# A change to a kernel

A Trainium2 kernel in Tile. Each change is traced through the code before it is run; then its result is given, and at the end why.

## The inputs

From the reference program:

~~~python
kernel_name = 'mk_seq_postln_d2_jaxref_r4_9bc4da'
~~~

The reference program's inputs, by name, type and shape:

~~~text
L0_attn_data: float32 [4, 1024, 1024]
L0_attn_weight: float32 [1024, 1024]
L0_attn_mask: int32 [1024, 1024]
L0_ffn_weight: float32 [1024, 1024]
L0_ffn_bias: float32 [1024]
L0_ffn_lora_A: float32 [3, 16, 1024]
L0_ffn_lora_B: float32 [3, 1024, 16]
L0_ffn_lora_start_indices: int32 [4]
L1_attn_Win: float32 [128, 1024]
L1_attn_bin: float32 [128]
L1_attn_ln1_w: float32 [4, 128]
L1_attn_ln1_b: float32 [4, 128]
L1_attn_phz_re: float32 [4, 128]
L1_attn_phz_im: float32 [4, 128]
L1_attn_lc_re: float32 [4, 128]
L1_attn_lc_im: float32 [4, 128]
L1_attn_sc_lin: float32 [4, 128]
L1_attn_ln2_w: float32 [4, 128]
L1_attn_ln2_b: float32 [4, 128]
L1_attn_W1: float32 [4, 512, 128]
L1_attn_b1: float32 [4, 512]
L1_attn_W2: float32 [4, 128, 512]
L1_attn_b2: float32 [4, 128]
L1_attn_lnl_w: float32 [128]
L1_attn_lnl_b: float32 [128]
L1_attn_Wout: float32 [1024, 128]
L1_attn_bout: float32 [1024]
L1_ffn_W: float32 [1024, 1024]
L1_ffn_b: float32 [1024]
L1_ffn_A: float32 [8, 16, 1024]
L1_ffn_B: float32 [8, 1024, 16]
L1_ffn_router_W: float32 [8, 1024]
L1_ffn_router_b: float32 [8]
~~~

## The kernel

This version passes the check below.

~~~python
from contextlib import ExitStack
from functools import partial
import concourse.bass as bass
import concourse.tile as tile
from concourse import mybir
from concourse._compat import with_exitstack
from concourse.bass import ds
from concourse.masks import make_identity
F32 = mybir.dt.float32
I32 = mybir.dt.int32
AF = mybir.ActivationFunctionType
ALU = mybir.AluOpType
AX = mybir.AxisListType
PSUM = bass.MemoryType.PSUM
P = 128
NB = 4
S = 1024
D = 1024
NT = NB * S // P
TB = S // P
KC = D // P
HF = 512
BLK = 32
N_LORA, R0 = 3, 16
N_EXP, R1 = 8, 16
LORA_SCALE0 = 1.0
LORA_SCALE1 = 2.0
Q_START, Q_STOP = 179, S - 1
DEPTH, DIM, DFF = 4, 128, 512
FC = DFF // P
EPS = 1e-5
U = 512
NU = NB * S // U
HU = U // 2
LAYER = 13
_NAMES = ["ln1_w", "ln1_b", "phz_re", "phz_im", "lc_re", "lc_im", "sc_lin", "ln2_w", "ln2_b", "b2"]
COL = {n: i * DEPTH for i, n in enumerate(_NAMES)}
COL["b1"] = len(_NAMES) * DEPTH
COL["bin"] = COL["b1"] + DEPTH * FC
COL["lnl_w"] = COL["bin"] + 1
COL["lnl_b"] = COL["bin"] + 2
NCOL = COL["bin"] + 3
@with_exitstack
def block_kernel(
    ctx: ExitStack,
    tc: tile.TileContext,
    x_d: bass.AP,
    xT_d: bass.AP,
    w0_d: bass.AP,
    mask_d: bass.AP,
    w1_d: bass.AP,
    bias1_d: bass.AP,
    a1_d: bass.AP,
    b1_d: bass.AP,
    start_d: bass.AP,
    win_d: bass.AP,
    par_d: bass.AP,
    mw1_d: bass.AP,
    mw2_d: bass.AP,
    wout_d: bass.AP,
    bout_d: bass.AP,
    w3_d: bass.AP,
    bias3_d: bass.AP,
    a3_d: bass.AP,
    b3_d: bass.AP,
    rw_d: bass.AP,
    rb_d: bass.AP,
    out_d: bass.AP,
):
    nc = tc.nc
    V, A, G, T = nc.vector, nc.scalar, nc.gpsimd, nc.tensor
    NR0 = N_LORA * R0
    NR1 = N_EXP * R1
    const = ctx.enter_context(tc.tile_pool(name="const", bufs=1))
    small = ctx.enter_context(tc.tile_pool(name="small", bufs=2))
    sb = ctx.enter_context(tc.tile_pool(name="sb", bufs=1))
    def dram(name, shape):
        return tc.dram_tile(shape, F32, name=name)
    a1_s = dram("a1_s", [KC, P, D])
    a3_s = dram("a3_s", [KC, P, D])
    a0q_s = dram("a0q_s", [7, 2, P, 4, HU])
    a1q_s = [dram(f"a1q{b}_s", [7, 2, P, 4, HU]) for b in range(NB)]
    a3q_s = [dram(f"a3q{b}_s", [7, P, 4, HF]) for b in range(NB)]
    lo_s = [dram(f"lo{i}_s", [P, D]) for i in range(4)]
    win_s = dram("win_s", [P, KC, DIM])
    wout_s = dram("wout_s", [P, D])
    bias3_s = dram("bias3_s", [1, D])
    mw_s = [dram(f"mw{l}_s", [P, 2 * DFF]) for l in range(DEPTH)]
    ct_s = [dram(f"ct{l}_s", [P, S]) for l in range(DEPTH)]
    sn_s = [dram(f"sn{l}_s", [P, S]) for l in range(DEPTH)]
    x2_s = [[dram(f"x2_{g}_{i}_s", [P, 2, 4, HU]) for i in range(2)] for g in range(NU)]
    x3_s = [dram(f"x3_{g}_s", [P, 2, 2, 2, 4, P]) for g in range(NU)]
    blocks = const.tile([P, P], F32, name="blocks")
    G.memset(blocks, 0.0)
    for i in range(P // BLK):
        G.memset(blocks[ds(i * BLK, BLK), ds(i * BLK, BLK)], 1.0)
    ident = const.tile([P, P], F32, name="ident")
    make_identity(nc, ident)
    ones = const.tile([P, P], F32, name="ones")
    G.memset(ones, 1.0)
    cen = const.tile([P, P], F32, name="cen")
    V.tensor_scalar(cen, ident, -1.0 / DIM, None, ALU.add)
    avg_d = const.tile([P, 32], F32, name="avg_d")
    G.memset(avg_d, 1.0 / D)
    avg_c = const.tile([P, 32], F32, name="avg_c")
    G.memset(avg_c, 1.0 / DIM)
    eps = const.tile([P, 1], F32, name="eps")
    G.memset(eps, EPS)
    par = const.tile([P, NCOL], F32, name="par")
    nc.sync.dma_start(par, par_d)
    def col(name, i=0):
        return par[:, COL[name] + i : COL[name] + i + 1]
    def cols(name, n=DEPTH):
        return par[:, COL[name] : COL[name] + n]
    rad = const.tile([P, DEPTH], F32, name="rad")
    g1i = const.tile([P, DEPTH], F32, name="g1i")
    g2i = const.tile([P, DEPTH], F32, name="g2i")
    b1c = const.tile([P, DEPTH * FC], F32, name="b1c")
    b2c = const.tile([P, DEPTH], F32, name="b2c")
    binc = const.tile([P, 1], F32, name="binc")
    bias1c = const.tile([P, KC], F32, name="bias1c")
    boutc = const.tile([P, KC], F32, name="boutc")
    csc = const.tile([P, DEPTH, P], F32, name="csc")
    sel = const.tile([P, NB], F32, name="sel")
    own = const.tile([P, N_EXP], F32, name="own")
    rw = const.tile([P, KC, N_EXP], F32, name="rw")
    rb = const.tile([P, N_EXP], F32, name="rb")
    def big(name, shape, tag, bufs):
        return sb.tile(shape, F32, name=name, tag=tag, bufs=bufs)
    def half_tile(name):
        return big(name, [P, U], "act", 8)
    def k8(name, shape):
        return big(name, shape, "k8", 8)
    def whole(name, shape):
        return big(name, shape, "whole", 2)
    def pair(name):
        return big(name, [P, 2, D], "pair", 2)
    def block(name, shape):
        return big(name, shape, "blk", 5)
    def c4(name):
        return big(name, [P, D], "c4", 3)
    stp = ctx.enter_context(tc.tile_pool(name="ps_st", bufs=1, space=PSUM))
    mmp = ctx.enter_context(tc.tile_pool(name="ps_mm", bufs=4, space=PSUM))
    pcp = ctx.enter_context(tc.tile_pool(name="ps_pc", bufs=2, space=PSUM))
    stats = stp.tile([P, 2, HU], F32, name="stats")
    def stat(tag, n):
        return stats[:, ("sd", "sc").index(tag), :n]
    accp = ctx.enter_context(tc.tile_pool(name="ps_acc", bufs=1, space=PSUM))
    def bank():
        return mmp.tile([P, U], F32, name="mm", tag="mm")
    def spot(name):
        return pcp.tile([P, U], F32, name=name, tag="pc")
    def centre_rows(w, n, out=None):
        out = w if out is None else out
        rs = small.tile([P, 1], F32, name="crow", tag="crow", bufs=4)
        k = w.shape[0]
        A.activation(w, w, AF.Identity, accum_out=rs[:k])
        V.tensor_scalar(rs[:k], rs[:k], 1.0 / n, None, ALU.mult)
        V.tensor_scalar(out, w, rs[:k], None, ALU.subtract)
    def rstd_rows(sums, n, avg, tag):
        seg = n // 4
        ps = stat(tag, S // 4)
        for j in range(4):
            T.matmul(
                ps[ds(32 * j, 32), :seg], lhsT=avg, rhs=sums[:, ds(j * seg, seg)],
                start=True, stop=True, tile_position=(0, 32 * j),
            )
        sd = small.tile([P, S // 4], F32, name="sd", tag=tag, bufs=1)
        A.activation(sd[:, :seg], ps[:, :seg], AF.Sqrt, bias=eps)
        V.reciprocal(sd[:, :seg], sd[:, :seg])
        return sd, seg
    def spread(dst, sd, seg):
        for j in range(4):
            G.partition_broadcast(
                dst[:, ds(j * seg, seg)], sd[32 * j : 32 * j + 1, :seg], channels=P
            )
    mark = [None]
    def prep_lora(a_d, b_d, ka, kb, n):
        at = c4("at_raw")
        a = at[:, : KC * n].rearrange("p (c n) -> p c n", n=n)
        nc.sync.dma_start(a, a_d)
        aT = c4("aT")
        for g in range(2):
            tp = spot("aTp")
            for c in range(4):
                T.transpose(tp[:n, ds(c * P, P)], a[:, 4 * g + c, :], ident)
            A.copy(aT[:n, ds(g * HF, HF)], tp[:n, :])
        G.dma_start(lo_s[ka][:n, :], aT[:n, :])
        b = c4("b_raw")
        nc.sync.dma_start(b[:n, :], b_d)
        centre_rows(b[:n, :], D)
        G.dma_start(lo_s[kb][:n, :], b[:n, :])
    prep_lora(a1_d, b1_d, 0, 1, NR0)
    starts = small.tile([P, 4], I32, name="starts", bufs=1)
    nc.sync.dma_start(starts, start_d.partition_broadcast(P))
    startf = small.tile([P, 4], F32, name="startf", bufs=1)
    V.tensor_copy(startf, starts)
    need = small.tile([P, 1], F32, name="need", bufs=1)
    G.memset(need, 2.0)
    for row, n in ((R0, 1), (2 * R0, 2), (64, 0), (64 + R0, 1), (64 + 2 * R0, 2)):
        G.affine_select(
            out=need, in_=need, compare_op=ALU.is_ge, fill=2.0 + n,
            base=row - 1, pattern=[[0, 1]], channel_multiplier=-1,
        )
    for b in range(NB):
        le = small.tile([P, 4], F32, name="le")
        V.tensor_scalar(le, startf, float(b), None, ALU.is_le)
        cnt = small.tile([P, 1], F32, name="cnt")
        V.tensor_reduce(cnt, le, AX.X, ALU.add)
        V.tensor_scalar(
            sel[:, b : b + 1], cnt, need, LORA_SCALE0, ALU.is_equal, ALU.mult
        )
    braw = small.tile([2 * KC, P], F32, name="braw", bufs=1)
    nc.sync.dma_start(braw[:KC, :], bias1_d.rearrange("o (c p) -> (o c) p", p=P))
    nc.sync.dma_start(braw[KC:, :], bout_d.rearrange("o (c p) -> (o c) p", p=P))
    btp = stat("sd", 2 * KC)
    T.transpose(btp, braw, ident[: 2 * KC, : 2 * KC])
    bcol = small.tile([P, 2 * KC], F32, name="bcol", bufs=1)
    V.tensor_copy(bcol, btp)
    def centre_cols(dst, src):
        tot = stat("sd", KC)
        T.matmul(tot, lhsT=ones, rhs=src, start=True, stop=True)
        m = small.tile([P, 1], F32, name="mcol")
        V.tensor_reduce(m, tot, AX.X, ALU.add)
        V.tensor_scalar(m, m, 1.0 / D, None, ALU.mult)
        V.tensor_scalar(dst, src, m, None, ALU.subtract)
    centre_cols(bias1c, bcol[:, :KC])
    SLOTS0 = (0, 5, 4, 1, 6, 2, 3)
    SLOTS1 = (0, 5, 4, 1, 3, 2, 6)
    def left_sums(lo, hi, out, e):
        s1, s2, s3, s4 = out
        e.tensor_tensor(s1, lo[1], hi[1], ALU.add)
        e.tensor_tensor(s2, s1, lo[0], ALU.subtract)
        e.tensor_tensor(s3, lo[0], lo[1], ALU.subtract)
        e.tensor_tensor(s4, hi[0], s2, ALU.subtract)
    def right_sums(lo, hi, out, e):
        t1, t2, t3, t4 = out
        e.tensor_tensor(t1, lo[1], lo[0], ALU.subtract)
        e.tensor_tensor(t2, hi[1], t1, ALU.subtract)
        e.tensor_tensor(t3, hi[1], lo[1], ALU.subtract)
        e.tensor_tensor(t4, hi[0], t2, ALU.subtract)
    def halves(w):
        return [w[:, ds(j * HF, HF)] for j in range(2)]
    def store_operands(q, c, w, s1, s2, s4, dma):
        def put_slot(k, t):
            if len(q.shape) == 5:
                dma(q[k, :, :, c, :].rearrange("o p n -> p o n"),
                    t.rearrange("p (o n) -> p o n", n=HU))
            else:
                dma(q[k, :, c, :], t)
        x, y = halves(w[:, 0, :]), halves(w[:, 1, :])
        for k, t in enumerate((x[0], x[1], y[0], y[1], s1, s2, s4)):
            put_slot(k, t)
    def x_tiles():
        return [k8("xT", [P, U // P, 4, P]) for _ in range(2)]
    xT = x_tiles()
    w0 = [None] * KC
    w0p = []
    first = [bank() for _ in range(4)] + [spot("mm") for _ in range(2)]
    def first_x(c):
        return xT[c // 4][:, :, c % 4, :]
    for n, c in enumerate((0, 4, 1, 5, 2, 6, 3, 7)):
        tag, bufs = (("blk", 5), ("h", 2), ("blk", 5), ("blk", 5))[n % 4]
        mk = sb.tile([P, D], I32, name="mk", tag=tag, bufs=bufs)
        nc.sync.dma_start(mk, mask_d[ds(c * P, P), :])
        if c < 4:
            w0p.append(k8("w0", [P, 2, D]))
        w = w0[c] = w0p[c % 4][:, c // 4, :]
        nc.sync.dma_start(w, w0_d[ds(c * P, P), :])
        nc.sync.dma_start(
            first_x(c), xT_d[ds(0, U // P), :, c, :].rearrange("t p n -> p t n")
        )
        rows = small.tile([P, D // BLK], F32, name="rows", tag="rows")
        V.tensor_reduce(rows, mk.rearrange("p (n j) -> p n j", j=BLK), AX.X, ALU.add)
        sums = stat(("sd", "sc")[n % 2], D // BLK)
        T.matmul(sums, lhsT=blocks, rhs=rows, start=True, stop=True)
        keep = small.tile([P, D // BLK, 1], F32, name="keep", tag="keep")
        V.tensor_scalar(keep.rearrange("p n j -> p (n j)"), sums, 0.0, None, ALU.is_gt)
        w3d = w.rearrange("p (n j) -> p n j", j=BLK)
        V.tensor_tensor(w3d, w3d, keep.to_broadcast([P, D // BLK, BLK]), ALU.mult)
        V.tensor_tensor(w[:, ds(c * P, P)], w[:, ds(c * P, P)], ident, ALU.add)
        centre_rows(w, D)
        for o in range(6):
            T.matmul(
                first[o].rearrange("p (t n) -> p t n", n=P), lhsT=w[:, ds(o * P, P)],
                rhs=first_x(c), start=(n == 0), stop=(n == KC - 1),
            )
    last_pe = [None]
    def in_turn(ins):
        if last_pe[0] is not None:
            tc.add_manual_dep(
                ins.ins, last_pe[0].ins.name,
                mybir.DependencyInfo(
                    mybir.DependencyClass.NoSync, mybir.DependencyReason.DATA
                ),
                reason="dense order",
            )
        last_pe[0] = ins
    def product(ps, lhs, rhs, n):
        for c in range(n):
            ins = T.matmul(ps, lhsT=lhs(c), rhs=rhs(c), start=(c == 0), stop=(c == n - 1))
            if c == 0:
                in_turn(ins)
        return ps
    plan = {}
    taken = {}
    clock = [12]
    def put(at, *pieces):
        plan.setdefault(at, []).extend(pieces)
    def put_in(lo, hi, pieces):
        n, most = len(pieces), 0
        while True:
            free = [k for k in range(lo, hi + 1) for _ in range(most + 1 - taken.get(k, 0))]
            if len(free) >= n:
                break
            most += 1
        for i, piece in enumerate(pieces):
            k = free[i * len(free) // n]
            taken[k] = taken.get(k, 0) + 1
            put(k, piece)
    def tick():
        for piece in plan.pop(clock[0], ()):
            piece()
        clock[0] += 1
    def square_in(z, bias, ssum, start):
        s3 = ssum.rearrange("p (t n) -> p t n", n=HU)
        kw = {} if bias is None else dict(bias=bias)
        if start:
            A.activation(s3, z, AF.Square, **kw)
        else:
            sq = big("sq", [P, U], "sq", 2)
            A.activation(sq.rearrange("p (t n) -> p t n", n=HU), z, AF.Square, **kw)
            V.tensor_tensor(ssum, ssum, sq, ALU.add)
    def norm_rows(ssum):
        rs = big("rs", [P, U], "rs", 2)
        sd, seg = rstd_rows(ssum, U, avg_d, "sd")
        spread(rs, sd, seg)
        return rs
    def z_tiles():
        return [k8("z1", [P, 2, 4, HU]) for _ in range(2)]
    def t_tiles(shape):
        return [k8("tt", [P, 2] + shape) for _ in range(2)]
    def moving(z, t):
        return (z[0][0], t[0][1], t[0][0], t[1][0], z[1][1], z[1][0], t[1][1])
    def t_out(t, cs=None):
        o = [t[0][:, 0], t[0][:, 1], t[1][:, 0], t[1][:, 1]]
        return o if cs is None else [a[:, cs, :] for a in o]
    def project(q, ops, z, after):
        for p in range(2):
            cs = ds(2 * p, 2)
            c11, c12 = z[0][:, 0, cs, :], z[0][:, 1, cs, :]
            c21, c22 = z[1][:, 0, cs, :], z[1][:, 1, cs, :]
            for i in range(7):
                w = block("wq", [P, 4, HU])
                nc.sync.dma_start(w, q[SLOTS0[i], p])
                ps = bank().rearrange("p (o n) -> p o n", n=HU)
                for o in range(2):
                    product(ps[:, o, :], lambda c: w[:, c, ds(o * P, P)], ops[i], 4)
                if i == 0:
                    A.copy(c11, ps)
                elif i == 1:
                    V.tensor_tensor(c21, ps, c11, ALU.add)
                elif i == 2:
                    V.tensor_tensor(c12, ps, c21, ALU.add)
                elif i == 3:
                    V.tensor_tensor(c22, ps, c12, ALU.add)
                    V.tensor_tensor(c21, ps, c21, ALU.add)
                elif i == 4:
                    V.tensor_tensor(c12, ps, c12, ALU.add)
                elif i == 5:
                    V.tensor_tensor(c11, ps, c11, ALU.add)
                    after(p, 0)
                else:
                    V.tensor_tensor(c21, ps, c21, ALU.add)
                    after(p, 1)
                tick()
    def load_x(g):
        x = x_tiles()
        for j in range(2):
            mark[0] = nc.sync.dma_start(
                x[j],
                xT_d[ds(g * (U // P), U // P), :, ds(4 * j, 4), :].rearrange("t p c n -> p t c n"),
            )
        quarter = [[x[j][:, ds(2 * h, 2)] for h in range(2)] for j in range(2)]
        t = t_tiles([2, 4, P])
        right_sums(quarter[0], quarter[1], t_out(t), G)
        return [
            (lambda a: lambda c: a[:, :, c, :])(a) for a in moving(quarter, [[k[:, 0], k[:, 1]] for k in t])
        ]
    def mixed(z, t):
        q = [[z[j][:, h] for h in range(2)] for j in range(2)]
        return [
            (lambda a: lambda c: a[:, c, :])(a) for a in moving(q, [[k[:, 0], k[:, 1]] for k in t])
        ]
    def stage0(ops):
        ssum, z, t = big("ssum", [P, U], "ssum", 2), z_tiles(), t_tiles([4, HU])
        def after(p, j):
            cs = ds(2 * p, 2)
            for c in range(2 * p, 2 * p + 2):
                square_in(z[j][:, :, c, :], None, ssum, p == 0 and j == 0 and c == 0)
            if j:
                right_sums(
                    [z[0][:, h, cs, :] for h in range(2)], [z[1][:, h, cs, :] for h in range(2)],
                    t_out(t, cs), (G, V)[p],
                )
        project(a0q_s, ops, z, after)
        return mixed(z, t), norm_rows(ssum)
    def finish_ln(z, ssum, bias):
        rs = norm_rows(ssum)
        for c in range(KC):
            r = rs if len(z[c].shape) == 2 else rs.rearrange("p (t n) -> p t n", n=HU)
            V.scalar_tensor_tensor(z[c], z[c], bias[:, c : c + 1], r, ALU.add, ALU.mult)
    def stage1(g, ops, rs, q):
        ssum = big("ssum", [P, U], "ssum", 2)
        z = [whole("z2", [P, 2, 4, HU]) for _ in range(2)]
        r4 = rs.rearrange("p (t o n) -> p t o n", o=1, n=HU).to_broadcast([P, 2, 2, HU])
        def after(p, j):
            y = z[j][:, :, ds(2 * p, 2), :]
            V.tensor_tensor(y, y, r4, ALU.mult)
            for c in range(2 * p, 2 * p + 2):
                k = 4 * j + c
                square_in(z[j][:, :, c, :], bias1c[:, k : k + 1], ssum, k == 0)
        project(q, ops, z, after)
        chunks = [z[c // 4][:, :, c % 4, :] for c in range(KC)]
        finish_ln(chunks, ssum, bias1c)
        for j in range(2):
            nc.sync.dma_start(x2_s[g][j], z[j])
        def into():
            if g % 2 == 0:
                hs[g // 2] = big("h", [P, S], "h", 2)
            win = c4("win")
            nc.sync.dma_start(win, win_s.rearrange("p c n -> p (c n)"))
            ps = spot("hp")
            product(
                ps.rearrange("p (t n) -> p t n", n=HU),
                lambda c: win[:, ds(c * DIM, DIM)], lambda c: chunks[c], KC,
            )
            A.activation(hs[g // 2][:, ds((g % 2) * U, U)], ps, AF.Identity, bias=binc)
        return into
    def leave(g):
        st, z = {}, []
        def piece(o):
            if o == 0:
                st["w"] = c4("wout")
                nc.sync.dma_start(st["w"], wout_s)
                st["sum"] = big("ssum", [P, U], "ssum", 2)
            y = half_tile("x3")
            nc.sync.dma_start(
                y.rearrange("p (t n) -> p t n", n=HU), x2_s[g][o // 4][:, :, o % 4, :]
            )
            ps = product(
                spot("mo"), lambda _: st["w"][:, ds(o * P, P)],
                lambda _: hs[g // 2][:, ds((g % 2) * U, U)], 1,
            )
            V.tensor_tensor(y, ps, y, ALU.add)
            square_in(
                y.rearrange("p (t n) -> p t n", n=HU), boutc[:, o : o + 1], st["sum"], o == 0
            )
            z.append(y)
            if o == KC - 1:
                done()
        def done():
            finish_ln(z, st["sum"], boutc)
            if g % 2 == 0:
                qs[g // 2] = small.tile([P, 2, KC], F32, name="qs", tag="qs")
            lo, hi = ((Q_START, U), (0, Q_STOP - U))[g % 2]
            for c in range(KC):
                for i in range(2):
                    nc.sync.dma_start(
                        x3_s[g][:, i, c // 4, :, c % 4, :],
                        z[c][:, ds(i * HU, HU)].rearrange("p (m n) -> p m n", n=P),
                    )
                junk = big("sq", [P, U], "sq", 2)
                A.activation(
                    junk[:, lo:hi], z[c][:, lo:hi], AF.Identity,
                    accum_out=qs[g // 2][:, g % 2, c : c + 1],
                )
        return [partial(piece, o) for o in range(KC)]
    def route(qs):
        q = small.tile([P, KC], F32, name="q", tag="q")
        V.tensor_tensor(q, qs[:, 0, :], qs[:, 1, :], ALU.add)
        V.tensor_scalar(q, q, 1.0 / (Q_STOP - Q_START), None, ALU.mult)
        lg = stat("sd", N_EXP)
        for c in range(KC):
            qr = small.tile([P, P], F32, name="qr", tag="qr")
            V.tensor_scalar(qr, ones, q[:, c : c + 1], None, ALU.mult)
            T.matmul(lg, lhsT=qr, rhs=rw[:, c, :], start=(c == 0), stop=(c == KC - 1))
        e = small.tile([P, N_EXP], F32, name="e", tag="e")
        V.tensor_tensor(e, lg, rb, ALU.add)
        mx = small.tile([P, 1], F32, name="mx", tag="mx")
        V.tensor_reduce(mx, e, AX.X, ALU.max)
        V.tensor_scalar(e, e, mx, None, ALU.subtract)
        A.activation(e, e, AF.Exp)
        tot = small.tile([P, 1], F32, name="tot", tag="tot")
        V.tensor_reduce(tot, e, AX.X, ALU.add)
        V.reciprocal(tot, tot)
        V.tensor_tensor(e, e, own, ALU.mult)
        mine = small.tile([P, 1], F32, name="mine", tag="mine")
        V.tensor_reduce(mine, e, AX.X, ALU.add)
        g = small.tile([P, 1], F32, name="gate", tag="gate")
        V.tensor_scalar(g, mine, tot, LORA_SCALE1, ALU.mult, ALU.mult)
        return g
    def stage3(g, wq, bias3):
        for i in range(2):
            x = [block("x3", [P, 2, 4, P]) for _ in range(2)]
            for j in range(2):
                nc.sync.dma_start(x[j], x3_s[g][:, i, j])
            s12, s4 = (block("s", [P, 2, 4, P]) for _ in range(2))
            left_sums(
                [x[0][:, m] for m in range(2)], [x[1][:, m] for m in range(2)],
                (s12[:, 0], s12[:, 1], x[0][:, 1], s4[:, 0]), G,
            )
            ops = (
                x[0][:, 0], s12[:, 1], s12[:, 0], x[0][:, 1], s4[:, 0], x[1][:, 0], x[1][:, 1]
            )
            z = whole("z4", [P, 2, D])
            (c11, c12), (c21, c22) = (halves(z[:, m, :]) for m in range(2))
            bl, br = halves(bias3)
            st = small.tile([P, 2, 2], F32, name="st4", tag="st4", bufs=4)
            def squares(m, n):
                sq = big("sq", [P, U], "sq", 2)
                A.activation(
                    sq, z[:, m, ds(n * HF, HF)], AF.Square, accum_out=st[:, m, n : n + 1]
                )
            for k in range(7):
                ps = product(bank(), lambda c: ops[k][:, c, :], lambda c: wq[k][:, c, :], 4)
                if k == 0:
                    V.tensor_tensor(c11, ps, bl, ALU.add)
                    V.tensor_tensor(c12, ps, br, ALU.add)
                elif k == 1:
                    V.tensor_tensor(c21, ps, c12, ALU.add)
                elif k == 2:
                    V.tensor_tensor(c12, ps, c21, ALU.add)
                    G.tensor_tensor(c21, c21, bl, ALU.add)
                    G.tensor_tensor(c21, c21, br, ALU.subtract)
                elif k == 3:
                    V.tensor_tensor(c22, ps, c12, ALU.add)
                    squares(1, 1)
                    V.tensor_tensor(c21, ps, c21, ALU.add)
                elif k == 4:
                    V.tensor_tensor(c12, ps, c12, ALU.add)
                    squares(0, 1)
                elif k == 5:
                    V.tensor_tensor(c11, ps, c11, ALU.add)
                    squares(0, 0)
                else:
                    V.tensor_tensor(c21, ps, c21, ALU.add)
                    squares(1, 0)
                tick()
            for m in range(2):
                r = small.tile([P, 1], F32, name="r4", tag="r4", bufs=4)
                V.tensor_scalar(st[:, m, 1:2], st[:, m, 1:2], 1.0 / D, EPS, ALU.mult, ALU.add)
                A.activation(r, st[:, m, 0:1], AF.Sqrt, bias=st[:, m, 1:2], scale=1.0 / D)
                V.reciprocal(r, r)
                V.tensor_scalar(z[:, m, :], z[:, m, :], r, None, ALU.mult)
                nc.sync.dma_start(out_d[ds(g * U + (2 * i + m) * P, P), :], z[:, m, :])
    def merge(w_of, ka, kb, n, gate, sums, q, dma):
        st = {}
        at = (0, 64) if n <= 64 else (0, 0)
        def start():
            st["a"], st["b"] = aT, b = c4("aT"), c4("b")
            for k in sorted(set(at)):
                nc.sync.dma_start(aT[ds(k, n), :], lo_s[ka][:n, :])
                nc.sync.dma_start(b[ds(k, n), :], lo_s[kb][:n, :])
                V.tensor_scalar(b[ds(k, n), :], b[ds(k, n), :], gate(k), None, ALU.mult)
        def add(c, i, js):
            if "a" not in st:
                start()
            if c not in st:
                st[c] = w_of(c)
            for j in js:
                k = at[j]
                ps = product(
                    spot("mg"), lambda _: st["a"][ds(k, n), ds((4 * i + c) * P, P)],
                    lambda _: st["b"][ds(k, n), ds(j * HF, HF)], 1,
                )
                w = st[c][:, i, ds(j * HF, HF)]
                V.tensor_tensor(w, w, ps, ALU.add)
            if i and 1 in js:
                w = st[c]
                s1, s2, s4 = (half_tile("s") for _ in range(3))
                x = halves(w[:, 0, :])
                sums(x, halves(w[:, 1, :]), (s1, s2, x[1], s4), V)
                store_operands(q, c, w, s1, s2, s4, dma)
        if n <= 64:
            return [partial(add, c, i, (0, 1)) for c in range(4) for i in range(2)]
        return [partial(add, c, i, (j,)) for c in range(4) for i in range(2) for j in range(2)]
    def reload(src, c):
        w = pair("w")
        for i in range(2):
            nc.sync.dma_start(w[:, i, :], src[4 * i + c])
        return w
    def channel_rs(h):
        sq = big("csq", [P, S], "t", 2)
        A.activation(sq, h, AF.Square)
        sd, seg = rstd_rows(sq, S, avg_c, "sc")
        rs = big("crs", [P, S], "t", 2)
        spread(rs, sd, seg)
        return rs
    def sequence(b, at):
        st = {}
        def first(l):
            st["ct"], st["sn"] = ct, sn = big("ct", [P, S], "ct", 1), big("sn", [P, S], "sn", 1)
            nc.sync.dma_start(ct, ct_s[l])
            nc.sync.dma_start(sn, sn_s[l])
            st["mw"] = big("mw", [P, 2 * DFF], "mw", 1)
            nc.sync.dma_start(st["mw"], mw_s[l])
            y = channel_rs(hs[b])
            V.tensor_tensor(y, hs[b], y, ALU.mult)
            A.activation(y, y, AF.Silu, bias=col("ln1_b", l), scale=col("ln1_w", l))
            st["u"] = u = big("u", [P, S], "t", 2)
            decay = rad[:, l : l + 1].to_broadcast([P, S])
            V.tensor_tensor(u, ct, y, ALU.mult)
            V.tensor_tensor_scan(u, decay, u, g1i[:, l : l + 1], ALU.mult, ALU.add)
            V.tensor_tensor(y, sn, y, ALU.mult)
            V.tensor_tensor_scan(y, decay, y, g2i[:, l : l + 1], ALU.mult, ALU.add)
            V.tensor_tensor(u, ct, u, ALU.mult)
            V.tensor_tensor(y, sn, y, ALU.mult)
            V.tensor_tensor(u, u, y, ALU.add)
        def convolved(l):
            for j in range(2):
                js = ds(j * HF, HF)
                cv = spot("cv")
                T.matmul(cv, lhsT=csc[:, l, :], rhs=st["u"][:, js], start=True, stop=True)
                V.tensor_tensor(hs[b][:, js], hs[b][:, js], cv, ALU.add)
        def second(l):
            st["y"] = y = channel_rs(hs[b])
            V.tensor_tensor(y, hs[b], y, ALU.mult)
        def forward(l, step):
            mw, items = st["mw"], range(2 * FC)
            for n in items[2 * step - 2 : 2 * step] if step else ():
                j, f = divmod(n, FC)
                if f == 0:
                    st["o"] = accp.tile([P, HF], F32, name="o2", tag="o2")
                T.matmul(
                    st["o"], lhsT=mw[:, ds(DFF + f * DIM, DIM)], rhs=st[n],
                    start=(f == 0), stop=(f == FC - 1),
                )
                if f == FC - 1:
                    hj = hs[b][:, ds(j * HF, HF)]
                    V.scalar_tensor_tensor(hj, st["o"], b2c[:, l : l + 1], hj, ALU.add, ALU.add)
            for n in items[2 * step : 2 * step + 2]:
                j, f = divmod(n, FC)
                a = spot("a_ps")
                T.matmul(
                    a, lhsT=mw[:, ds(f * P, P)], rhs=st["y"][:, ds(j * HF, HF)],
                    start=True, stop=True,
                )
                st[n] = s = big("a_sb", [P, HF], "a_sb", 4)
                A.activation(s, a, AF.Silu, bias=b1c[:, l * FC + f : l * FC + f + 1])
        def final():
            y = channel_rs(hs[b])
            V.tensor_tensor(hs[b], hs[b], y, ALU.mult)
        for l in range(DEPTH):
            base = int(at + LAYER * l)
            put(base, partial(first, l))
            put(base + 5, partial(convolved, l))
            put(base + 6, partial(second, l))
            for step in range(FC + 1):
                put(base + 8 + step, partial(forward, l, step))
            for k in (5, 8, 9, 10, 11, 12):
                taken[base + k] = taken.get(base + k, 0) + 1
        put(int(at + LAYER * DEPTH), final)
    hs, qs = {}, {}
    def adapt1(b, w_of=None, dma=nc.sync.dma_start):
        return merge(
            w_of or partial(reload, a1_s), 0, 1, NR0, lambda k: sel[ds(k, NR0), b : b + 1],
            left_sums, a1q_s[b], dma,
        )
    def adapt3(b):
        return merge(
            partial(reload, a3_s), 2, 3, NR1, lambda k: route(qs[b]),
            right_sums, a3q_s[b], nc.sync.dma_start,
        )
    def after_final(b):
        return 56 * (b + 1) + 5 + LAYER * DEPTH + 2
    for b in range(NB):
        sequence(b, 56 * (b + 1) + 5)
    for g in range(NU):
        at = 28 * g + 31
        taken[at] = taken.get(at, 0) + 1
    for b in range(NB):
        if b:
            put_in(56 * b - 12, 56 * b + 6, adapt1(b))
        at = after_final(b)
        put_in(at, at + (23, 15)[b == 3], leave(2 * b) + leave(2 * b + 1))
        put_in(*((at + 25, at + 41) if b < 3 else (299, 306)), adapt3(b))
    ssum0 = big("ssum", [P, U], "ssum", 2)
    z1, t1 = z_tiles(), t_tiles([4, HU])
    def evict0(o, ps):
        z = z1[o // 4][:, :, o % 4, :]
        A.copy(z, ps.rearrange("p (t n) -> p t n", n=HU))
        square_in(z, None, ssum0, o == 0)
    for o in range(6):
        evict0(o, first[o])
    def prep_weight(dst, src, c, tile_of):
        w = tile_of("w")
        for i in range(2):
            k, wi = 4 * i + c, w[:, i, :]
            mark[0] = nc.sync.dma_start(wi, src[ds(k * P, P), :])
            V.tensor_tensor(wi[:, ds(k * P, P)], wi[:, ds(k * P, P)], ident, ALU.add)
            centre_rows(wi, D)
            G.dma_start(dst[k], wi)
        return w
    w1p = [
        prep_weight(a1_s, w1_d, c, pair if c < 2 else lambda n: whole(n, [P, 2, D]))
        for c in range(4)
    ]
    pieces = adapt1(0, lambda c: w1p[c], G.dma_start)
    for o in (6, 7):
        ps = bank()
        product(
            ps.rearrange("p (t n) -> p t n", n=P), lambda c: w0[c][:, ds(o * P, P)], first_x, KC
        )
        evict0(o, ps)
        for piece in pieces[4 * (o - 6) : 4 * (o - 5)]:
            piece()
        clock[0] += 1
    quarter = [[z1[j][:, h] for h in range(2)] for j in range(2)]
    right_sums(quarter[0], quarter[1], t_out(t1), V)
    rs1 = norm_rows(ssum0)
    win = c4("win_raw")
    win3 = win.rearrange("p (c n) -> p c n", n=DIM)
    nc.sync.dma_start(win3, win_d)
    wr = small.tile([P, KC, 1], F32, name="wr", bufs=1)
    V.tensor_reduce(wr.rearrange("p c o -> p (c o)"), win3, AX.X, ALU.add)
    V.tensor_scalar(wr, wr, 1.0 / DIM, None, ALU.mult)
    V.tensor_tensor(win3, win3, wr.to_broadcast([P, KC, DIM]), ALU.subtract)
    G.dma_start(win_s, win3)
    for dst, src, n in ((binc, cols("bin", 1), 1), (b2c, cols("b2"), DEPTH)):
        cp = stat("sd", DEPTH)
        T.matmul(cp[:, :n], lhsT=cen, rhs=src, start=True, stop=True)
        V.tensor_copy(dst, cp[:, :n])
    for c in range(4):
        w = w0p[c]
        x = halves(w[:, 0, :])
        s1, s2, s4 = (half_tile("s") for _ in range(3))
        left_sums(x, halves(w[:, 1, :]), (s1, s2, x[1], s4), G)
        store_operands(a0q_s, c, w, s1, s2, s4, G.dma_start)
    def enter(g, ops, rs):
        put(28 * g + 31, stage1(g, ops, rs, a1q_s[g // 2]))
    nxt = load_x(1)
    enter(0, mixed(z1, t1), rs1)
    with tc.issue_after(mark[0].ins):
        for l in range(DEPTH):
            V.tensor_scalar(csc[:, l, :], cen, col("sc_lin", l), None, ALU.mult)
            mw = c4("mw_raw")
            nc.sync.dma_start(mw[:, :DFF], mw1_d[l])
            bp = stat("sd", FC)
            for f in range(FC):
                T.matmul(
                    bp[:, f : f + 1], lhsT=mw[:, ds(f * P, P)], rhs=col("ln2_b", l),
                    start=True, stop=True,
                )
            V.tensor_tensor(
                b1c[:, ds(l * FC, FC)], par[:, ds(COL["b1"] + l * FC, FC)], bp, ALU.add
            )
            V.tensor_scalar(mw[:, :DFF], mw[:, :DFF], col("ln2_w", l), None, ALU.mult)
            m2 = mw[:, DFF:].rearrange("p (f n) -> p f n", n=DIM)
            nc.sync.dma_start(m2, mw2_d[l])
            mr = small.tile([P, FC, 1], F32, name="mr")
            V.tensor_reduce(mr.rearrange("p f o -> p (f o)"), m2, AX.X, ALU.add)
            V.tensor_scalar(mr, mr, 1.0 / DIM, None, ALU.mult)
            V.tensor_tensor(m2, m2, mr.to_broadcast([P, FC, DIM]), ALU.subtract)
            G.dma_start(mw_s[l], mw)
        wo = c4("wout_raw")
        nc.sync.dma_start(wo, wout_d)
        op = stat("sd", KC)
        for c in range(KC):
            T.matmul(
                op[:, c : c + 1], lhsT=wo[:, ds(c * P, P)], rhs=col("lnl_b"),
                start=True, stop=True,
            )
        V.tensor_tensor(bcol[:, KC:], bcol[:, KC:], op, ALU.add)
        centre_cols(boutc, bcol[:, KC:])
        V.tensor_scalar(wo, wo, col("lnl_w"), None, ALU.mult)
        centre_rows(wo, D)
        G.dma_start(wout_s, wo)
        NLV = 10
        pc = small.tile([P, NLV, DEPTH], F32, name="pc", bufs=1)
        ps = small.tile([P, NLV, DEPTH], F32, name="ps", bufs=1)
        def new(tag, bufs=None):
            return small.tile([P, DEPTH], F32, name=tag, tag=tag, bufs=bufs)
        re, im = cols("phz_re"), cols("phz_im")
        m, t0, t1 = new("m", 1), new("t0"), new("t1")
        V.tensor_scalar(t0, re, -1.0, None, ALU.mult)
        V.tensor_tensor(m, re, t0, ALU.max)
        V.tensor_tensor(m, m, im, ALU.max)
        V.tensor_scalar(t1, im, -1.0, None, ALU.mult)
        V.tensor_tensor(m, m, t1, ALU.max)
        ms, a, b = new("ms", 1), new("a", 1), new("b", 1)
        V.tensor_scalar(ms, m, 1e-30, None, ALU.max)
        V.reciprocal(ms, ms)
        V.tensor_tensor(a, re, ms, ALU.mult)
        V.tensor_tensor(b, im, ms, ALU.mult)
        def sumsq(dst, u, v):
            w = new("sq4")
            V.tensor_tensor(dst, u, u, ALU.mult)
            V.tensor_tensor(w, v, v, ALU.mult)
            V.tensor_tensor(dst, dst, w, ALU.add)
        q, z, nrm, inv = new("q4", 1), new("z", 1), new("nrm", 1), new("inv", 1)
        sumsq(q, a, b)
        V.tensor_scalar(z, q, 1e-20, None, ALU.is_lt)
        V.tensor_tensor(a, a, z, ALU.add)
        V.tensor_tensor(q, q, z, ALU.add)
        A.activation(nrm, q, AF.Sqrt)
        V.reciprocal(inv, nrm)
        V.tensor_tensor(inv, inv, q, ALU.mult)
        V.tensor_tensor(nrm, nrm, inv, ALU.add)
        V.tensor_scalar(nrm, nrm, 0.5, None, ALU.mult)
        V.reciprocal(inv, nrm)
        V.tensor_tensor(pc[:, 0, :], a, inv, ALU.mult)
        V.tensor_tensor(ps[:, 0, :], b, inv, ALU.mult)
        V.tensor_tensor(nrm, nrm, m, ALU.mult)
        A.activation(rad, nrm, AF.Tanh)
        def unit(c, s):
            f = new("f")
            sumsq(f, c, s)
            V.tensor_scalar(f, f, -0.5, 1.5, ALU.mult, ALU.add)
            V.tensor_tensor(c, c, f, ALU.mult)
            V.tensor_tensor(s, s, f, ALU.mult)
        unit(pc[:, 0, :], ps[:, 0, :])
        for k in range(1, NLV):
            c0, s0, c1, s1 = pc[:, k - 1, :], ps[:, k - 1, :], pc[:, k, :], ps[:, k, :]
            w, v = new("w"), new("v")
            V.tensor_tensor(w, s0, s0, ALU.mult)
            V.tensor_tensor(v, c0, c0, ALU.mult)
            V.tensor_tensor(c1, v, w, ALU.subtract)
            V.scalar_tensor_tensor(s1, c0, 2.0, s0, ALU.mult, ALU.mult)
            unit(c1, s1)
        w, v = new("w"), new("v")
        V.tensor_tensor(w, pc[:, 0, :], cols("lc_re"), ALU.mult)
        V.tensor_tensor(v, ps[:, 0, :], cols("lc_im"), ALU.mult)
        V.tensor_tensor(g1i, w, v, ALU.subtract)
        w, v = new("w"), new("v")
        V.tensor_tensor(w, pc[:, 0, :], cols("lc_im"), ALU.mult)
        V.tensor_tensor(v, ps[:, 0, :], cols("lc_re"), ALU.mult)
        V.tensor_tensor(w, w, v, ALU.add)
        V.tensor_scalar(g2i, w, -1.0, None, ALU.mult)
        for l in range(DEPTH):
            ct, sn = big("ct", [P, S], "ct", 1), big("sn", [P, S], "sn", 1)
            V.memset(ct[:, 0:1], 1.0)
            V.memset(sn[:, 0:1], 0.0)
            for k in range(NLV):
                n = 1 << k
                ck, sk = pc[:, k, l : l + 1], ps[:, k, l : l + 1]
                lo, hi = ds(0, n), ds(n, n)
                w1t = big("w1t", [P, S], "t", 2)
                V.tensor_scalar(w1t[:, :n], sn[:, lo], sk, None, ALU.mult)
                V.scalar_tensor_tensor(
                    ct[:, hi], ct[:, lo], ck, w1t[:, :n], ALU.mult, ALU.subtract
                )
                w2t = big("w2t", [P, S], "t", 2)
                V.tensor_scalar(w2t[:, :n], ct[:, lo], sk, None, ALU.mult)
                V.scalar_tensor_tensor(
                    sn[:, hi], sn[:, lo], ck, w2t[:, :n], ALU.mult, ALU.add
                )
            G.dma_start(ct_s[l], ct)
            G.dma_start(sn_s[l], sn)
        G.memset(own, 1.0)
        G.affine_select(
            out=own, in_=own, compare_op=ALU.is_ge, fill=0.0,
            base=0, pattern=[[-R1, N_EXP]], channel_multiplier=1,
        )
        G.affine_select(
            out=own, in_=own, compare_op=ALU.is_ge, fill=0.0,
            base=R1 - 1, pattern=[[R1, N_EXP]], channel_multiplier=-1,
        )
        nc.sync.dma_start(rw, rw_d)
        nc.sync.dma_start(rb, rb_d.partition_broadcast(P))
    ops, rs = stage0(nxt)
    nxt = load_x(2)
    enter(1, ops, rs)
    with tc.issue_after(mark[0].ins):
        prep_lora(a3_d, b3_d, 2, 3, NR1)
        b3r = c4("b3r")[:1, :]
        nc.sync.dma_start(b3r, bias3_d)
        centre_rows(b3r, D)
        G.dma_start(bias3_s, b3r)
        for c in range(4):
            prep_weight(a3_s, w3_d, c, pair)
    for g in range(2, NU):
        ops, rs = stage0(nxt)
        if g + 1 < NU:
            nxt = load_x(g + 1)
        enter(g, ops, rs)
    bias3 = big("bias3", [P, D], "bias3", 1)
    nc.sync.dma_start(bias3, bias3_s.partition_broadcast(P))
    for g in range(NU):
        if g % 2 == 0:
            wq = []
            for k in range(7):
                w = k8("w3q", [P, 4, HF])
                nc.sync.dma_start(w, a3q_s[g // 2][SLOTS1[k]])
                wq.append(w)
        stage3(g, wq, bias3)
    assert not plan
def _layout(inputs):
    import numpy as np
    g = {k: np.asarray(v) for k, v in inputs.items()}
    def chunked(w):
        return w.reshape(w.shape[0], KC, P).transpose(2, 1, 0)
    x = g["L0_attn_data"].reshape(NB * S, D)
    p = {k[len("L1_attn_"):]: v for k, v in g.items() if k.startswith("L1_attn_")}
    par = [p[n].T for n in _NAMES]
    par.append(p["b1"].reshape(DEPTH * FC, P).T)
    par += [p[n].reshape(DIM, 1) for n in ("bin", "lnl_w", "lnl_b")]
    arrays = {
        "x": x,
        "xT": x.reshape(NT, P, KC, P).transpose(0, 3, 2, 1),
        "w0": g["L0_attn_weight"].T,
        "mask": g["L0_attn_mask"].T,
        "w1": g["L0_ffn_weight"].T,
        "bias1": g["L0_ffn_bias"].reshape(1, D),
        "a1": chunked(g["L0_ffn_lora_A"].reshape(N_LORA * R0, D)),
        "b1": g["L0_ffn_lora_B"].transpose(0, 2, 1).reshape(N_LORA * R0, D),
        "starts": g["L0_ffn_lora_start_indices"].reshape(1, 4),
        "win": chunked(p["Win"]),
        "par": np.concatenate(par, axis=1),
        "mw1": p["W1"].transpose(0, 2, 1),
        "mw2": p["W2"].reshape(DEPTH, DIM, FC, P).transpose(0, 3, 2, 1),
        "wout": p["Wout"].T,
        "bout": p["bout"].reshape(1, D),
        "w3": g["L1_ffn_W"].T,
        "bias3": g["L1_ffn_b"].reshape(1, D),
        "a3": chunked(g["L1_ffn_A"].reshape(N_EXP * R1, D)),
        "b3": g["L1_ffn_B"].transpose(0, 2, 1).reshape(N_EXP * R1, D),
        "rw": chunked(g["L1_ffn_router_W"]),
        "rb": g["L1_ffn_router_b"].reshape(1, N_EXP),
    }
    return {f"in_{k}_dram": np.ascontiguousarray(v) for k, v in arrays.items()}
def kernel(**inputs):
    import concourse.bacc as _bacc
    from concourse.bass_utils import run_bass_kernel_spmd as _run
    nc = _bacc.Bacc("TRN2", target_bir_lowering=False, num_devices=1)
    arrays = _layout(inputs)
    args = [
        nc.dram_tensor(n, a.shape, mybir.dt.from_np(a.dtype), kind="ExternalInput").ap()
        for n, a in arrays.items()
    ]
    args.append(nc.dram_tensor("out_0_dram", (NB * S, D), F32, kind="ExternalOutput").ap())
    with tile.TileContext(nc) as tc:
        block_kernel(tc, *args)
    r = _run(nc, [arrays], core_ids=[0])
    return r.results[0]["out_0_dram"].reshape(NB, S, D)
~~~

## The check

Each version is built for the chip and then run in the instruction-level simulator with its race detector on. The run must end, and the outputs must be finite and agree with the reference within bounds. A version can fail by a data race, a semaphore race, a deadlock, NaN or inf, wrong values, a read of memory that it has not written, or a refusal by the build. The simulator fills memory that was never written with NaN and refuses most reads of bytes that still belong to an earlier tile. Tile gives a tile its slot at its first write; tiles of one tag take their slots in the order in which the code first writes them, while other ready work may be reordered; a deadlock over slots is found when the kernel is built.

## Change 1, to the kernel above

~~~diff
--- before.py
+++ after.py
@@ -138,7 +138,9 @@
     def block(name, shape):
         return big(name, shape, "blk", 5)
     def c4(name):
-        return big(name, [P, D], "c4", 3)
+        return big(name, [P, D], "c4", 2)
+    def rank(name):
+        return big(name, [P, D], "rank", 2)
     stp = ctx.enter_context(tc.tile_pool(name="ps_st", bufs=1, space=PSUM))
     mmp = ctx.enter_context(tc.tile_pool(name="ps_mm", bufs=4, space=PSUM))
     pcp = ctx.enter_context(tc.tile_pool(name="ps_pc", bufs=2, space=PSUM))
@@ -176,10 +178,10 @@
             )
     mark = [None]
     def prep_lora(a_d, b_d, ka, kb, n):
-        at = c4("at_raw")
+        at = rank("at_raw")
         a = at[:, : KC * n].rearrange("p (c n) -> p c n", n=n)
         nc.sync.dma_start(a, a_d)
-        aT = c4("aT")
+        aT = rank("aT")
         for g in range(2):
             tp = spot("aTp")
             for c in range(4):
@@ -430,7 +432,7 @@
                 hs[g // 2] = big("h", [P, S], "h", 2)
             win = c4("win")
             nc.sync.dma_start(win, win_s.rearrange("p c n -> p (c n)"))
-            ps = spot("hp")
+            ps = bank()
             product(
                 ps.rearrange("p (t n) -> p t n", n=HU),
                 lambda c: win[:, ds(c * DIM, DIM)], lambda c: chunks[c], KC,
@@ -449,7 +451,7 @@
                 y.rearrange("p (t n) -> p t n", n=HU), x2_s[g][o // 4][:, :, o % 4, :]
             )
             ps = product(
-                spot("mo"), lambda _: st["w"][:, ds(o * P, P)],
+                bank(), lambda _: st["w"][:, ds(o * P, P)],
                 lambda _: hs[g // 2][:, ds((g % 2) * U, U)], 1,
             )
             V.tensor_tensor(y, ps, y, ALU.add)
@@ -513,7 +515,7 @@
             ops = (
                 x[0][:, 0], s12[:, 1], s12[:, 0], x[0][:, 1], s4[:, 0], x[1][:, 0], x[1][:, 1]
             )
-            z = whole("z4", [P, 2, D])
+            z = (whole if g or i else k8)("z4", [P, 2, D])
             (c11, c12), (c21, c22) = (halves(z[:, m, :]) for m in range(2))
             bl, br = halves(bias3)
             st = small.tile([P, 2, 2], F32, name="st4", tag="st4", bufs=4)
@@ -558,7 +560,7 @@
         st = {}
         at = (0, 64) if n <= 64 else (0, 0)
         def start():
-            st["a"], st["b"] = aT, b = c4("aT"), c4("b")
+            st["a"], st["b"] = aT, b = rank("aT"), rank("b")
             for k in sorted(set(at)):
                 nc.sync.dma_start(aT[ds(k, n), :], lo_s[ka][:n, :])
                 nc.sync.dma_start(b[ds(k, n), :], lo_s[kb][:n, :])
@@ -571,7 +573,7 @@
             for j in js:
                 k = at[j]
                 ps = product(
-                    spot("mg"), lambda _: st["a"][ds(k, n), ds((4 * i + c) * P, P)],
+                    bank(), lambda _: st["a"][ds(k, n), ds((4 * i + c) * P, P)],
                     lambda _: st["b"][ds(k, n), ds(j * HF, HF)], 1,
                 )
                 w = st[c][:, i, ds(j * HF, HF)]
@@ -651,40 +653,46 @@
         def final():
             y = channel_rs(hs[b])
             V.tensor_tensor(hs[b], hs[b], y, ALU.mult)
+        conv, layer = (4, LAYER - 1.5) if b == NB - 1 else (5, LAYER)
         for l in range(DEPTH):
-            base = int(at + LAYER * l)
+            base = int(at + layer * l)
             put(base, partial(first, l))
-            put(base + 5, partial(convolved, l))
-            put(base + 6, partial(second, l))
+            put(base + conv, partial(convolved, l))
+            put(base + conv + 1, partial(second, l))
             for step in range(FC + 1):
-                put(base + 8 + step, partial(forward, l, step))
-            for k in (5, 8, 9, 10, 11, 12):
-                taken[base + k] = taken.get(base + k, 0) + 1
-        put(int(at + LAYER * DEPTH), final)
+                put(base + conv + 3 + step, partial(forward, l, step))
+            for k in (0, 3, 4, 5, 6, 7):
+                k += base + conv
+                taken[k] = taken.get(k, 0) + 1
+        put(int(at + layer * DEPTH), final)
     hs, qs = {}, {}
     def adapt1(b, w_of=None, dma=nc.sync.dma_start):
         return merge(
             w_of or partial(reload, a1_s), 0, 1, NR0, lambda k: sel[ds(k, NR0), b : b + 1],
             left_sums, a1q_s[b], dma,
         )
-    def adapt3(b):
-        return merge(
-            partial(reload, a3_s), 2, 3, NR1, lambda k: route(qs[b]),
+    def adapt3(b, lo, hi):
+        gate = {}
+        def weigh():
+            gate[0] = route(qs[b])
+        put(lo, weigh)
+        put_in(lo + 3, hi, merge(
+            partial(reload, a3_s), 2, 3, NR1, lambda k: gate[0],
             right_sums, a3q_s[b], nc.sync.dma_start,
-        )
-    def after_final(b):
-        return 56 * (b + 1) + 5 + LAYER * DEPTH + 2
+        ))
     for b in range(NB):
-        sequence(b, 56 * (b + 1) + 5)
+        sequence(b, 56 * (b + 1) + 7)
     for g in range(NU):
-        at = 28 * g + 31
+        at = 28 * g + 33
         taken[at] = taken.get(at, 0) + 1
     for b in range(NB):
         if b:
-            put_in(56 * b - 12, 56 * b + 6, adapt1(b))
-        at = after_final(b)
-        put_in(at, at + (23, 15)[b == 3], leave(2 * b) + leave(2 * b + 1))
-        put_in(*((at + 25, at + 41) if b < 3 else (299, 306)), adapt3(b))
+            put_in(56 * b - 4, 56 * b + 8, adapt1(b))
+        lo, hi, gate = (
+            56 * b + 117 + 2 * (b == 2), 56 * b + 140, 56 * b + 143
+        ) if b < NB - 1 else (279, 292, 296)
+        put_in(lo, hi, leave(2 * b) + leave(2 * b + 1))
+        adapt3(b, gate, gate + (20, 9)[b == NB - 1])
     ssum0 = big("ssum", [P, U], "ssum", 2)
     z1, t1 = z_tiles(), t_tiles([4, HU])
     def evict0(o, ps):
@@ -706,7 +714,7 @@
         prep_weight(a1_s, w1_d, c, pair if c < 2 else lambda n: whole(n, [P, 2, D]))
         for c in range(4)
     ]
-    pieces = adapt1(0, lambda c: w1p[c], G.dma_start)
+    pieces = adapt1(0, lambda c: w1p[c], A.dma_start)
     for o in (6, 7):
         ps = bank()
         product(
@@ -736,16 +744,17 @@
         x = halves(w[:, 0, :])
         s1, s2, s4 = (half_tile("s") for _ in range(3))
         left_sums(x, halves(w[:, 1, :]), (s1, s2, x[1], s4), G)
-        store_operands(a0q_s, c, w, s1, s2, s4, G.dma_start)
+        store_operands(a0q_s, c, w, s1, s2, s4, A.dma_start)
     def enter(g, ops, rs):
-        put(28 * g + 31, stage1(g, ops, rs, a1q_s[g // 2]))
-    nxt = load_x(1)
-    enter(0, mixed(z1, t1), rs1)
-    with tc.issue_after(mark[0].ins):
-        for l in range(DEPTH):
+        put(28 * g + 33, stage1(g, ops, rs, a1q_s[g // 2]))
+    def mw_prep(l):
+        def load():
             V.tensor_scalar(csc[:, l, :], cen, col("sc_lin", l), None, ALU.mult)
-            mw = c4("mw_raw")
+            st["mw"] = mw = c4("mw_raw")
             nc.sync.dma_start(mw[:, :DFF], mw1_d[l])
+            nc.sync.dma_start(mw[:, DFF:].rearrange("p (f n) -> p f n", n=DIM), mw2_d[l])
+        def work():
+            mw = st["mw"]
             bp = stat("sd", FC)
             for f in range(FC):
                 T.matmul(
@@ -757,25 +766,33 @@
             )
             V.tensor_scalar(mw[:, :DFF], mw[:, :DFF], col("ln2_w", l), None, ALU.mult)
             m2 = mw[:, DFF:].rearrange("p (f n) -> p f n", n=DIM)
-            nc.sync.dma_start(m2, mw2_d[l])
             mr = small.tile([P, FC, 1], F32, name="mr")
             V.tensor_reduce(mr.rearrange("p f o -> p (f o)"), m2, AX.X, ALU.add)
             V.tensor_scalar(mr, mr, 1.0 / DIM, None, ALU.mult)
             V.tensor_tensor(m2, m2, mr.to_broadcast([P, FC, DIM]), ALU.subtract)
             G.dma_start(mw_s[l], mw)
-        wo = c4("wout_raw")
-        nc.sync.dma_start(wo, wout_d)
-        op = stat("sd", KC)
-        for c in range(KC):
-            T.matmul(
-                op[:, c : c + 1], lhsT=wo[:, ds(c * P, P)], rhs=col("lnl_b"),
-                start=True, stop=True,
-            )
-        V.tensor_tensor(bcol[:, KC:], bcol[:, KC:], op, ALU.add)
-        centre_cols(boutc, bcol[:, KC:])
-        V.tensor_scalar(wo, wo, col("lnl_w"), None, ALU.mult)
-        centre_rows(wo, D)
-        G.dma_start(wout_s, wo)
+        st = {}
+        return load, work
+    def wout_prep():
+        def load():
+            st["wo"] = wo = c4("wout_raw")
+            nc.sync.dma_start(wo, wout_d)
+        def work():
+            wo = st["wo"]
+            op = stat("sd", KC)
+            for c in range(KC):
+                T.matmul(
+                    op[:, c : c + 1], lhsT=wo[:, ds(c * P, P)], rhs=col("lnl_b"),
+                    start=True, stop=True,
+                )
+            V.tensor_tensor(bcol[:, KC:], bcol[:, KC:], op, ALU.add)
+            centre_cols(boutc, bcol[:, KC:])
+            V.tensor_scalar(wo, wo, col("lnl_w"), None, ALU.mult)
+            centre_rows(wo, D)
+            G.dma_start(wout_s, wo)
+        st = {}
+        return load, work
+    def tables():
         NLV = 10
         pc = small.tile([P, NLV, DEPTH], F32, name="pc", bufs=1)
         ps = small.tile([P, NLV, DEPTH], F32, name="ps", bufs=1)
@@ -868,23 +885,30 @@
         )
         nc.sync.dma_start(rw, rw_d)
         nc.sync.dma_start(rb, rb_d.partition_broadcast(P))
-    ops, rs = stage0(nxt)
-    nxt = load_x(2)
-    enter(1, ops, rs)
-    with tc.issue_after(mark[0].ins):
+    def last_prep():
         prep_lora(a3_d, b3_d, 2, 3, NR1)
         b3r = c4("b3r")[:1, :]
         nc.sync.dma_start(b3r, bias3_d)
         centre_rows(b3r, D)
         G.dma_start(bias3_s, b3r)
-        for c in range(4):
-            prep_weight(a3_s, w3_d, c, pair)
+    for n, (load, work) in enumerate([mw_prep(l) for l in range(DEPTH)] + [wout_prep()]):
+        put(24 + 4 * n, load)
+        put(28 + 4 * n, work)
+    put(27, tables)
+    put(68, last_prep)
+    for c in range(4):
+        put(72 + 5 * c, partial(prep_weight, a3_s, w3_d, c, pair))
+    nxt = load_x(1)
+    enter(0, mixed(z1, t1), rs1)
+    ops, rs = stage0(nxt)
+    nxt = load_x(2)
+    enter(1, ops, rs)
     for g in range(2, NU):
         ops, rs = stage0(nxt)
         if g + 1 < NU:
             nxt = load_x(g + 1)
         enter(g, ops, rs)
-    bias3 = big("bias3", [P, D], "bias3", 1)
+    bias3 = c4("bias3")
     nc.sync.dma_start(bias3, bias3_s.partition_broadcast(P))
     for g in range(NU):
         if g % 2 == 0:
~~~

### Trace

1. Hunks in order.
- `c4` goes from 3 to 2 buffers; a new tag `rank` has 2 buffers of [P, D].
- `prep_lora` and `merge.start` move `at_raw`/`aT`/`b` to `rank`.
- `into`, `leave` and `merge` take PSUM from `bank()` (tag mm, 4) instead of `spot` (tag pc, 2).
- The first `z4` takes tag k8.
- Sequence 3 uses `conv` 4 and `layer` 11.5.
- `adapt3` gets a separate `weigh` piece, and all tick ranges move.
- Some stores go to `A.dma_start`.
- Weight preparation becomes planned pieces, and both `issue_after` blocks go.
- `bias3` becomes a c4 tile.

2. Space. The c4 tag loses 4 KiB per partition, `rank` adds 8 KiB, and tag `bias3` disappears with 4 KiB. The net is zero. PSUM stays at 1+4+2+1 = 8 banks. k8 tiles are 2048 floats and `z4` [P,2,1024] is also 2048, so the k8 slot does not grow.

3. Clock. It starts at 12, and o=6,7 bring it to 14. `stage1(0)` runs inside `enter` before its `put`, ticks 14..27. Each further g takes 28 ticks, so `stage1(g)` ends with the clock at 28g+28, and `into(g)` is planned at 28g+33, in the future. Stage3 runs 224..335. The last planned piece is at or before 305, so `assert not plan` holds.

4. Preparation against readers. Loads are at 24,28,32,36,40 and works at 28,...,44, put while the clock is 14. At 28 the list holds work0, then load1. `tables` runs at 27. The first reader of `mw_s`, `ct_s`, `sn_s`, `csc`, `rad`, `g1i` is `first(0)` at 56+7 = 63. `wout_s` and `boutc` (44) are first read by `leave` at 117. `a3_s` is written at 72..87 and `lo_s[2]`, `lo_s[3]` at 68; `adapt3(0)` reads from 146. `rw`, `rb`, `own` (27) precede route at 143. Every writer precedes its reader.

5. Names. `tables` now keeps `t1`, `z`, `q`, `a`, `b` local, and the outer `t1` used in `enter(0, mixed(z1, t1), rs1)` is the tile pair. `st` in `mw_prep` is bound before `load` is called. In `adapt3`, `gate = {}` is local, and `weigh` at `lo` fills it before `lambda k: gate[0]` runs at lo+3 or later.

6. Does a sequence see half-updated `hs`? Starts are 63, 119, 175, 231. Finals are 115, 171, 227, and int(231+46) = 277. `into(1)`, `into(3)`, `into(5)`, `into(7)` are at 61, 117, 173, 229, before each start. Sequence 3 has bases 231, 242, 254, 265. `forward(0,4)` falls at 231+4+3+4 = 242, the tick of `first(1)`, but it is appended earlier, so the old `mw` is read before its single slot is refilled. The same holds at 265. The last forward is 276, before 277.

7. Tag h (2). `hs[2]` is first written by `into(4)` at 145; leaves of b=0 lie in 117..140. `hs[3]` is at 201; leaves of b=1 end by 196. Both slots are free in time.

8. Tag rank (2), both held through a merge. Spans: 12..13; 52..64; `last_prep` 68; 108..120; 146..163; 164..176; 202..219; 258..275; 299..305. None overlap, so no first write precedes a needed release.

9. Tag c4 (2). At 33 `win` stands beside `mw_raw` 2: two tiles. At 117 the `leave` piece takes `wout` and `into(3)` takes `win`: two. From 224 `bias3` holds one slot to the end. Can the rest live on one? `into(7)` uses `win` at 229, and `leave(4)` starts at 231. Each `leave` finishes before the next loads `wout`, and no merge uses c4 now. Slots come from a free pool, so no later tile must wait for `bias3` by position.

10. Tag whole (2). The two `z2` of `stage1(7)` are read by `into(7)` at 229, inside the first `z4` span 224..230. A whole-tag `z4` would need release after only 4 banks; here `k8` serves. k8 then holds 7 `w3q` + 1 = 8, with the `stage0`/`stage1` tiles already done. The second `z4` is first written at 231, after 229. At g=2 the new `w3q` follow all reads of the old ones.

11. Tag act (8). `leave` keeps up to eight `x3`, while a merge store needs three `s` tiles. Could they meet with six or more held? For b=0, 117..140 has 15 free ticks for 16 pieces, so `most` becomes 1 and the 39 entries give 117, 118, 119, 121, 122, ... `adapt1(2)` ends by 120 with three held: 3+3 = 6. For b=1 the pattern shifts by 56, and `adapt1(3)` ends by 176 with three held. Leaves 231..252 and 279..292 meet no merge.

12. Tags ssum, rs and t. One `ssum` belongs to the stage and one to the `leave`. `rs` is likewise two. In t, `u` is last read by `convolved`, one tick before `second` asks for two tiles. `tables` uses t at 27, before any sequence. Those counts close.

13. Banks. Each new `bank()` in `into`, `leave` and `merge` is evacuated by the next ScalarE or VectorE line before another is requested. The six `first` tiles are evicted before `merge` asks for a bank. `in_turn` edges point only to earlier code.

14. `stats` shares one bank between sd and sc. Route accumulates eight matmuls in sd; a `start=True` in sc between them would clear its bits. At 143, 199 and 296 no `channel_rs` stands in the same tick; at 255 the neighbour is `first(2)` at 254, earlier in code. The order rests on tracking of the shared `stats` tile at bank level. The columns differ, so this is the least directly visible ordering.

15. Deadlines. `adapt1(1)` ends by 64 and its reader starts at 70; for b=2, 120 before 126; for b=3, 176 before 182. `adapt3` ends by 163, 219, 275, 305 against readers at 224, 252, 280, 308. Leaves end by 252 and 292, before routes 255 and 296. `A.dma_start` is a plain fp32 copy on HWDGE, legal, and its DRAM tiles are tracked like the others. Removing `issue_after` drops only NoSync ordering edges.

16. Weighing. No tag demands a slot whose release lies later in the code, and every buffer has its writer earlier. The riskiest new access is `bias3` held in the two-slot c4 tag; it closes because `leave` and `into` need only one further slot at a time and merges moved to `rank`. The first `z4` closes by `whole if g or i else k8`. The forecast is a pass.

Verdict before the run: it passes the check (chance of passing: 86 in 100).

### Result

The version passed the check.

## Why change 1 passed

A near version deadlocked:

~~~text
DeadlockException: Deadlock detected!
Tile win_7235 (needed by I-7236, InstDMACopy from kernel.py::434) is waiting for a slot of tag 'c4' of pool 'sb' (bufs=2); all of that tag's slots are held by bias3_7112, wout_7226.
Tile x3_7560 (needed by I-7561, InstDMACopy from kernel.py::450) is waiting for a slot of tag 'act' of pool 'sb' (bufs=8); all of that tag's slots are held by x3_7229, x3_7255, x3_7324, x3_7346, x3_7363, x3_7379, x3_7424, x3_7463.
Tile ct_7632 (needed by I-7634, InstDMACopy from kernel.py::606) is waiting for a slot of tag 'ct' (without tag= or offset=, a tile's tag is its name) of pool 'sb' (bufs=1); all of that tag's slots are held by ct_7294.
[cut]
~~~

From that version to this one (the hunks that bear on the fault; one other is left out):

~~~diff
--- before.py
+++ after.py
@@ -516,5 +516,5 @@
                 x[0][:, 0], s12[:, 1], s12[:, 0], x[0][:, 1], s4[:, 0], x[1][:, 0], x[1][:, 1]
             )
-            z = whole("z4", [P, 2, D])
+            z = (whole if g or i else k8)("z4", [P, 2, D])
             (c11, c12), (c21, c22) = (halves(z[:, m, :]) for m in range(2))
             bl, br = halves(bias3)
@@ -679,6 +681,4 @@
             right_sums, a3q_s[b], nc.sync.dma_start,
         ))
-    def after_final(b):
-        return 56 * (b + 1) + 7 + LAYER * DEPTH + 2
     for b in range(NB):
         sequence(b, 56 * (b + 1) + 7)
@@ -689,7 +689,9 @@
         if b:
             put_in(56 * b - 4, 56 * b + 8, adapt1(b))
-        at = after_final(b)
-        put_in(at, at + (23, 15)[b == 3], leave(2 * b) + leave(2 * b + 1))
-        adapt3(b, *((at + 25, at + 45) if b < 3 else (299, 307)))
+        lo, hi, gate = (
+            56 * b + 117 + 2 * (b == 2), 56 * b + 140, 56 * b + 143
+        ) if b < NB - 1 else (279, 292, 296)
+        put_in(lo, hi, leave(2 * b) + leave(2 * b + 1))
+        adapt3(b, gate, gate + (20, 9)[b == NB - 1])
     ssum0 = big("ssum", [P, U], "ssum", 2)
     z1, t1 = z_tiles(), t_tiles([4, HU])
~~~

The easiest place to break is tag `c4`, cut to 2 slots while `bias3` holds one from code position 224 to the end. A `leave` keeps `wout` over all eight pieces, so `into(7)` at 28·7+33 = 229 must fall outside it.

In the near version `after_final(2)` is 56·3+7+52+2 = 229. Those pieces are planned before `enter(7)` adds `into`, so `wout` comes first. `win` then finds "bias3_7112, wout_7226". `wout` waits for later `leave` pieces, whose products `in_turn` places behind the `into` product: a cycle. The `act` and `ct` waits in the message follow from it.

Here `56 * b + 117 + 2 * (b == 2)` gives 231, so `win` is finished first. At 117 and 173 `wout` and `win` still share a tick, but `bias3` does not exist yet. In the passing kernel `c4` had 3 slots and `bias3` its own tag.

`(whole if g or i else k8)` closes a second risk. Both `z2` live until `into(7)` at 229; a `whole` `z4` would leave four banks undrained, and the fifth product comes before `into(7)`. The printed part of the message does not name `z4`. The deciding rule, that a slot must not wait on work ordered behind it, comes from the code and the message.

On a chip. No chip run of this version is shown, and a pass in the simulator leaves that open.

The trace in hindsight. The forecast was right. Step 9 decided it: `win` at 229, `leave(4)` from 231, beside `bias3`. Step 10 closed the other risk, `z4` against the two `z2`, by counting four banks.

Step 4 is false where it says "The first reader of `mw_s`, `ct_s`, `sn_s`, `csc`" is `first(0)` at 63. `csc` is read first by `convolved(0)` at 68; its writers at 24 to 36 still precede it. The other tick counts, among them the 39 entries in step 11, recount as stated.

The pass settles, in the simulator, the `stats` ordering that step 14 left to dependency tracking.

To carry over. When a long-lived tile moves into a shared tag with fewer slots, list which holders of that tag overlap at each scheduled tick, in append order, and check that no requester is ordered ahead of the work that frees its slot.
